# A change to a kernel

A Trainium2 kernel in raw Bass. Each change is traced through the code before it is run; then its result is given, and at the end why.

## The inputs

From the reference program:

~~~python
kernel_name = 'mk_hybrid_d1_jaxref_r8_ef65d2'
~~~

The reference program's inputs, by name, type and shape:

~~~text
L0_attn_a_x: float32 [4, 512, 128]
L0_attn_a_w_qkv: float32 [128, 384]
L0_attn_a_b_qkv: float32 [384]
L0_attn_a_w_proj: float32 [128, 128]
L0_attn_a_b_proj: float32 [128]
L0_attn_b_Wq: float32 [128, 128]
L0_attn_b_bq: float32 [128]
L0_attn_b_Wd: float32 [128, 32]
L0_attn_b_bd: float32 [32]
L0_attn_b_Wu: float32 [32, 256]
L0_attn_b_bu: float32 [256]
L0_attn_b_Wo: float32 [128, 128]
L0_attn_b_bo: float32 [128]
L0_ffn_wqkv: float32 [2, 128, 1536]
L0_ffn_q_scale: float32 [2, 64]
L0_ffn_k_scale: float32 [2, 64]
L0_ffn_wo: float32 [2, 512, 128]
L0_ffn_ln_g: float32 [2, 128]
L0_ffn_ln_b: float32 [2, 128]
L0_ffn_w1: float32 [2, 128, 682]
L0_ffn_b1: float32 [2, 682]
L0_ffn_w2: float32 [2, 341, 128]
L0_ffn_b2: float32 [2, 128]
~~~

## The kernel

This version passes the check below. Parts that the changes do not touch are left out, as marked.

~~~python
from contextlib import ExitStack
import numpy as np
import concourse.bass as bass
from concourse import mybir
F32 = mybir.dt.float32
F32R = mybir.dt.float32r
BF16 = mybir.dt.bfloat16
ACT = mybir.ActivationFunctionType
ALU = mybir.AluOpType
AX_X = mybir.AxisListType.X
P = 128
T = 512
NB = 2
BANKS = 8
HA, DA = 16, 8
# ... lines 16 to 18 left out
HW, DW, WIN = 8, 64, 64
PAIRS = HW // 2
SPAN = P + WIN
HID = 341
# ... lines 23 to 26 left out
_WIDTHS = [("ident", P), ("mean", P), ("cosq", T), ("sinq", T), ("cosk", T), ("sink", T),
# ... lines 28 to 38 left out
def constants():
# ... lines 40 to 45 left out
    col("mean")[:] = 1.0 / P
# ... lines 47 to 51 left out
    scale = base[None, :] ** ((t - T // 2) / np.float32(WIN // 2))[:, None]
    freqs, scale = (np.concatenate([a, a], -1).T for a in (freqs, scale))
    cos, sin = np.cos(freqs), np.sin(freqs)
    sin = sin * np.where(np.arange(DW) < DW // 2, -1, 1)[:, None]
    for name, table in (("cosq", cos * scale), ("sinq", sin * scale), ("cosk", cos / scale), ("sink", sin / scale)):
# ... lines 57 to 98 left out
def build(nc, a, out):
    x_d = a["L0_attn_a_x"]
    B = x_d.shape[0]
    with ExitStack() as top:
        def sb(name, shape, dt=F32, ctx=top):
            return ctx.enter_context(nc.sbuf_tensor(name, shape, dt))
        psum = top.enter_context(nc.psum_tensor("psum", [P, BANKS, T], F32))
        const = sb("const", [P, CONST_COLS])
        constb = sb("constb", [P, CONSTB_COLS], BF16)
        spread_w = sb("spread_w", [P, SPREAD_COLS], F32R)
        X = sb("X", [P, NB, T])
        Y = sb("Y", [P, NB, T])
        H = sb("H", [P, NB, T])
        eps = sb("eps", [P, 1])
        wa = sb("wa", [P, 3 * P])
        wpa = sb("wpa", [P, P])
        bqk = sb("bqk", [P, 3])
        bpa = sb("bpa", [P, 1])
        wq_b = sb("wq_b", [P, P])
        bq_b = sb("bq_b", [P, 1])
        wd_b = sb("wd_b", [P, 32])
        bd_b = sb("bd_b", [32, 1])
        wu_b = sb("wu_b", [33, 2 * P])
        wo_b = sb("wo_b", [P, P])
        bo_b = sb("bo_b", [P, 1])
        wqkv = sb("wqkv", [P, 3 * T])
        wo = sb("wo", [P, PAIRS, P])
        w1 = sb("w1", [P, 2 * HID])
        w2 = sb("w2", [P, 3, P])
        b1 = sb("b1", [P, 6])
        vecs = sb("vecs", [P, 3])
        qks = sb("qks", [P, 4])
        def cst(name, lo=0, n=None):
            s, e = CONST[name]
            return const[:, s + lo:e if n is None else s + lo + n]
        def cstb(name, lo=0, n=None):
            s, e = CONSTB[name]
            return constb[:, s + lo:e if n is None else s + lo + n]
        ident, mean_w = cst("ident"), cst("mean")
        def load_layer(sp, layer, sem):
            def row(name):
# ... lines 140 to 145 stand in the diff
                *((b1[0:w, 3 * part + i:3 * part + i + 1],
                   row("L0_ffn_b1")[:, HID * part + lo:HID * part + lo + w].rearrange("a (p c) -> (a p) c", c=1))
                  for part in range(2) for i, (lo, w) in enumerate(HID_BLOCKS)),
                (vecs[:, 0:1], row("L0_ffn_ln_g").rearrange("a (p c) -> (a p) c", c=1)),
                (vecs[:, 1:2], row("L0_ffn_ln_b").rearrange("a (p c) -> (a p) c", c=1)),
                (vecs[:, 2:3], row("L0_ffn_b2").rearrange("a (p c) -> (a p) c", c=1)),
            ):
                sp.dma_start(dst, src).then_inc(sem, 16)
                n += 16
            return n
        def load_layer_attention(sp, layer, sem):
# ... lines 157 to 164 stand in the diff
                    pieces.append((qks[DW * h:DW * h + DW, at:at + 1], v))
                    for s in range(2):
                        dst = DW * h + 32 * s
                        pieces.append((qks[dst:dst + 32, at + 2:at + 3], v[32 * (1 - s):32 * (1 - s) + 32, :]))
            for dst, src in pieces:
                sp.dma_start(dst, src).then_inc(sem, 16)
                n += 16
            return n
        parts_d = nc.dram_tensor("parts", [NB, 2, 3, P, T], BF16).ap()
        minus_ones = nc.dram_tensor("minus_ones", [1, HA, T], BF16).ap()
        s = Phase(nc, "load")
        casting = ExitStack()
        constb_f = casting.enter_context(nc.sbuf_tensor("constb_f", [P, CONSTB_COLS + SPREAD_COLS], F32))
        minus = casting.enter_context(nc.sbuf_tensor("minus", [HA, T], BF16))
        block = nc.Block()
        with block:
            @block.vector
            def _(dve):
                nc.vector.memset(minus[:, :], -1.0).then_inc(s("minus"), 1)
                dve.wait_ge(s("tables"), 16)
                nc.vector.tensor_copy(constb[:, :], constb_f[:, 0:CONSTB_COLS]).then_inc(s("tables_cast"), 1)
                nc.vector.tensor_copy(spread_w[:, :], constb_f[:, CONSTB_COLS:]).then_inc(s("tables_cast"), 1)
            @block.sync
            def _(sp):
                n = 0
                sp.dma_start(constb_f[:, :], a["constb"]).then_inc(s("tables"), 16)
                sp.wait_ge(s("minus"), 1)
                sp.dma_start(minus_ones[0], minus[:, :]).then_inc(s("loaded"), 16)
                n += 16
                wu = a["L0_attn_b_Wu"].rearrange("r (h c d) -> c r h d", c=2, d=DA)
                bu = a["L0_attn_b_bu"].rearrange("(o h c d) -> c o h d", o=1, c=2, d=DA)
                def column(v):
                    return v.rearrange("(p c) -> p c", c=1)
                for dst, src in (
                    (const[:, :], a["const"]),
                    (wa[:, :], a["L0_attn_a_w_qkv"]), (wpa[:, :], a["L0_attn_a_w_proj"]),
                    *((bqk[:, i:i + 1], column(a["L0_attn_a_b_qkv"][P * i:P * i + P])) for i in range(3)),
                    (bpa[:, :], column(a["L0_attn_a_b_proj"])),
                    (wq_b[:, :], a["L0_attn_b_Wq"]), (bq_b[:, :], column(a["L0_attn_b_bq"])),
                    (wd_b[:, :], a["L0_attn_b_Wd"]), (bd_b[:, :], column(a["L0_attn_b_bd"])),
                    (wu_b[0:32, 0:P].rearrange("r (h d) -> r h d", d=DA), wu[0]),
                    (wu_b[0:32, P:2 * P].rearrange("r (h d) -> r h d", d=DA), wu[1]),
                    (wu_b[32:33, 0:P].rearrange("r (h d) -> r h d", d=DA), bu[0]),
                    (wu_b[32:33, P:2 * P].rearrange("r (h d) -> r h d", d=DA), bu[1]),
                    (wo_b[:, :], a["L0_attn_b_Wo"]), (bo_b[:, :], column(a["L0_attn_b_bo"])),
# ... lines 210 to 216 stand in the diff
            def _(pool):
                nc.gpsimd.memset(eps[:, :], LN_EPS).then_inc(s("eps"), 1)
                pool.wait_ge(s("eps"), 1)
        s.close()
        casting.close()
        g = Kept()
        g.psum, g.X, g.Y, g.H, g.eps, g.cst = psum, X, Y, H, eps, cst
        g.cstb, g.ident, g.mean_w, g.x_d, g.wa, g.wpa = cstb, ident, mean_w, x_d, wa, wpa
        g.bqk, g.bpa, g.wq_b, g.bq_b, g.wd_b, g.bd_b = bqk, bpa, wq_b, bq_b, wd_b, bd_b
# ... lines 226 to 231 stand in the diff
                feed_forward(nc, g, layer, 0)
            attention_b(nc, g)
            with nc.Fori(0, 2) as layer:
                feed_forward(nc, g, layer, 1)
            store(nc, g, out, pair)
def shift_dve(nc, s, g, n):
    nc.vector.tensor_copy(g.H[0:64, n, :], g.Y[0:64, n, :])
    nc.vector.tensor_copy(g.H[64:P, n, 1:T], g.Y[64:P, n, 0:T - 1])
    nc.vector.memset(g.H[64:P, n, 0:1], 0.0).then_inc(s("shifted"), 1)
def attention_a(nc, a, g, pair):
    psum, X, Y, eps, cst, ident, mean_w = g.psum, g.X, g.Y, g.eps, g.cst, g.ident, g.mean_w
    wa, wpa, bqk, bpa, x_d, parts_d = g.wa, g.wpa, g.bqk, g.bpa, g.x_d, g.parts_d
    with ExitStack() as ctx:
        def sb(name, shape, dt=F32):
            return ctx.enter_context(nc.sbuf_tensor(name, shape, dt))
        QS = sb("QS", [P, NB, HA, T], BF16)
        KS = sb("KS", [P, NB, HA, T], BF16)
        VA = sb("VA", [P, NB, 4, HA, 16])
        OC = sb("OC", [P, NB, 4, T])
        with ExitStack() as prep:
            def sp_(name, shape, dt=F32):
                return prep.enter_context(nc.sbuf_tensor(name, shape, dt))
            XT = sp_("XT", [P, NB, 4, P])
            XC = sp_("XC", [P, NB, T])
            SQ = sp_("SQ", [P, NB, T])
            SD = sp_("SD", [P, NB, T])
            RS = sp_("RS", [P, NB, T])
            QF = sp_("QF", [P, NB, 2, T])
            PRT = sp_("PRT", [P, NB, 2, 3, T], BF16)
            R1 = sp_("R1", [P, NB, 2, T])
            s = Phase(nc, "a1")
            block = nc.Block()
            with block:
                @block.sync
                def _(sp):
                    for n in range(NB):
                        src = x_d[bass.ds(pair * NB + n, 1)].rearrange("a (t p) d -> p (a t) d", p=P)
                        sp.dma_start(XT[:, n, :, :], src).then_inc(s(f"x_loaded{n}"), 16)
                    for n in range(NB):
                        for w in range(2):
                            sp.wait_ge(s("split"), 2 * n + w + 1)
                            sp.dma_start(parts_d[n, w].rearrange("c (p) t -> p c t", p=P),
                                         PRT[:, n, w, :, :]).then_inc(s(f"parts_out{n}{w}"), 16)
                    sp.wait_ge(s("stacks_zero"), NB * 3)
                    for n in range(NB):
                        for w, dst in ((0, QS), (1, KS)):
                            sp.wait_ge(s(f"parts_out{n}{w}"), 16)
                            for i in range(3):
                                for j in range(3):
                                    part, slot = (i, 3 * i + j) if w == 0 else (j, 3 * i + j)
                                    src = parts_d[n, w, part].rearrange("(h d) t -> d h t", d=DA)
                                    sp.dma_start(dst[DA * slot:DA * slot + DA, n, :, :], src)\
                                      .then_inc(s("stacked"), 16)
                    for n in range(NB):
                        sp.dma_start(KS[GUARD_ROW:GUARD_ROW + 1, n, :, :],
                                     g.minus_ones).then_inc(s("stacked"), 16)
                    sp.wait_ge(s("stacked"), 16 * (NB * 2 * SLOTS + NB))
# ... lines 289 to 369 left out
        with ExitStack() as main:
# ... lines 371 to 382 left out
            with block:
                @block.tensor
                def _(pe):
                    def scores(unit, j):
# ... lines 387 to 429 left out
                    for u in range(LAG):
                        for j in range(2):
                            scores(u, j)
                    turn_maxima(0)
                    for u in range(UNITS):
                        ahead = u + LAG < UNITS
                        if ahead:
                            scores(u + LAG, 0)
# ... lines 438 to 440 left out
                        if ahead:
                            scores(u + LAG, 1)
# ... lines 443 to 470 left out
                def _(sp):
                    for u in range(UNITS):
                        n, h = where(u)
                        sp.wait_ge(s("row_made"), u + 1)
                        for j in range(2):
                            sp.dma_start(QS[GUARD_ROW:GUARD_ROW + 1, n, h + j, :], MROW[j:j + 1, u % 4, :])\
                              .then_inc(s(f"row_in{u % 4}"), 16)
                @block.scalar
                def _(act):
# ... lines 480 to 483 left out
                    for u in range(UNITS):
                        for j in range(2):
# ... lines 486 to 488 left out
                            for half in range(2):
                                i = head * 2 + half
                                act.wait_ge(s("scored_by_key"), i + 1)
                                nc.scalar.activation(PT[:, head % 8, 2 * half:2 * half + 2, :],
                                                     psum[:, SLOT[i % 2][0]:SLOT[i % 2][1] + 1, :], ACT.Exp,
                                                     scale=float(DA) ** -0.5).then_inc(s("exped"), 1)
# ... lines 495 to 498 left out
        with ExitStack() as tail:
# ... lines 500 to 506 left out
            with block:
# ... lines 508 to 527 left out
                def _(dve):
# ... lines 529 to 541 left out
                                                       scalar=bpa[:, 0:1], in1=X[:, n, :],
                                                       op0=ALU.add, op1=ALU.add).then_inc(s("x_new"), 1)
                    norm_dve(nc, dve, s, g, bufs)
                    for n in range(NB):
                        dve.wait_ge(s("y_new"), n + 1)
                        shift_dve(nc, s, g, n)
            s.close()
def ln_buffers(alloc):
    return {k: alloc("ln_" + k, [P, NB, T]) for k in ("centered", "squared", "sd", "recip")}
def norm_pe(nc, pe, s, g, b):
    psum, X, mean_w = g.psum, g.X, g.mean_w
    for n in range(NB):
        pe.wait_ge(s("x_new"), n + 1)
        nc.tensor.matmul(psum[:, 4 * n, :], mean_w, X[:, n, :], start=True, stop=True).then_inc(s("ln_mean"), 1)
    for n in range(NB):
        pe.wait_ge(s("ln_squared"), n + 1)
        nc.tensor.matmul(psum[:, 4 * n + 3, :], mean_w, b["squared"][:, n, :], start=True, stop=True)\
          .then_inc(s("ln_var"), 1)
def norm_act(nc, act, s, g, b):
    psum, eps = g.psum, g.eps
    for n in range(NB):
        act.wait_ge(s("ln_centered"), n + 1)
        nc.scalar.activation(b["squared"][:, n, :], b["centered"][:, n, :], ACT.Square).then_inc(s("ln_squared"), 1)
    for n in range(NB):
        act.wait_ge(s("ln_var"), n + 1)
        nc.scalar.activation(b["sd"][:, n, :], psum[:, 4 * n + 3, :], ACT.Sqrt, bias=eps[:, 0:1])\
          .then_inc(s("ln_sd"), 1)
def norm_dve(nc, dve, s, g, b):
    psum, X, Y = g.psum, g.X, g.Y
    for n in range(NB):
        dve.wait_ge(s("ln_mean"), n + 1)
        nc.vector.tensor_tensor(b["centered"][:, n, :], X[:, n, :], psum[:, 4 * n, :], ALU.subtract)\
          .then_inc(s("ln_centered"), 1)
    for n in range(NB):
        dve.wait_ge(s("ln_sd"), n + 1)
        nc.vector.reciprocal(b["recip"][:, n, :], b["sd"][:, n, :]).then_inc(s("ln_recip"), 1)
        dve.wait_ge(s("ln_recip"), n + 1)
# ... lines 579 to 601 stand in the diff
    wqkv, wo, w1, w2, b1, vecs, qks = g.wqkv, g.wo, g.w1, g.w2, g.b1, g.vecs, g.qks
    BLOCKS = 2 * PAIRS
    SQUARES = 6
    plan = feed_forward_schedule()
    order = []
    for stage, *i in plan:
        if stage == "project":
            order += [("main", *i), ("rot", *i)]
        elif stage == "ssq" and i[1] == 0:
            order += [("ssq", i[0])]
        elif stage in ("value", "wo", "mean", "var", "w2"):
            order += [(stage, *i)]
        elif stage == "spread":
            order += [("spread", i[0], 2 * i[1] + w) for w in range(2)]
        elif stage in ("scores", "by_key"):
            order += [(stage, *i, j, half) for j in range(2) for half in range(2)]
        elif stage == "sums":
            order += [("den", *i), ("num", *i)]
        elif stage == "w1":
            order += [("gate", *i), ("up", *i)]
    at = {use: i for i, use in enumerate(order)}
    def bank(*use):
        return at[use] % BANKS
    def last_read(use):
        kind, *i = use
        if kind in ("main", "rot"):
            return "rotated", BLOCKS * i[0] + i[1] + 1
        if kind == "value":
            return "v_copied", 4 * i[0] + i[1] + 1
        if kind == "spread":
            return "qk_ready", BLOCKS * i[0] + i[1] + 1
        if kind in ("scores", "by_key"):
            return "maxed" if kind == "scores" else "exped", 4 * i[0] + 2 * i[1] + i[2] + 1
        if kind in ("gate", "up"):
            return "hidden", 3 * i[0] + i[1] + 1
        return {"ssq": "sd", "den": "den_refined", "num": "o_ready", "wo": "y_mid", "mean": "ln_centered",
                "var": "ln_sd", "w2": "y_new"}[kind], i[0] + 1
    with ExitStack() as ctx:
        def sb(name, shape, dt=F32):
            return ctx.enter_context(nc.sbuf_tensor(f"f{call}_{name}", shape, dt))
        WR = sb("WR", [P, 2 * T])
        QZ = sb("QZ", [P, NB, HW, T])
        QB = sb("QB", [P, NB, HW, T], BF16)
        K = sb("K", [P, NB, PAIRS, T])
        KB = sb("KB", [P, NB, PAIRS, WIN + T], BF16)
        V = sb("V", [P, NB, 4, T])
        O = sb("O", [P, NB, PAIRS, T])
        SQ = sb("SQ", [P, SQUARES, T])
        R = sb("R", [P, T])
        RH = sb("RH", [P, T], F32R)
        RL = sb("RL", [P, T], F32R)
        MIX = sb("MIX", [P, 2, 2, T])
        PT = sb("PT", [P, 4, 4 * SPAN])
        M = sb("M", [P, 4, 4])
        D = sb("D", [P, 4, 4, P], BF16)
        RD = sb("RD", [P, 2, T])
        def centered(n):
            return K[:, n, 0, :]
        def ln_squared(n):
            return K[:, n, 1, :]
        def ln_sd(n):
            return K[:, n, 2, :]
        def hidden(n, part, blk):
            return QZ[:, n, 3 * part + blk, :]
        s = Phase(nc, f"f{call}")
        block = nc.Block()
# ... lines 668 to 680 stand in the diff
                for n in range(NB):
                    for j in range(2):
                        other = slice(DW * (1 - j), DW * (1 - j) + DW)
                        nc.gpsimd.memset(QZ[other, n, j:HW:2, :], 0.0).then_inc(s("zeroed"), 1)
                        pool.wait_ge(s("zeroed"), 3 * n + j + 1)
                    nc.gpsimd.memset(KB[:, n, :, 0:WIN], 0.0).then_inc(s("zeroed"), 1)
                    pool.wait_ge(s("zeroed"), 3 * n + 3)
                for stage, *i in plan:
                    if stage == "project":
                        n, b = i
                        pool.wait_ge(s("rotated"), BLOCKS * n + b + 1)
                        dst = K[:, n, b // 2, :] if b % 2 else O[:, n, b // 2, :]
                        nc.gpsimd.tensor_tensor(dst, MIX[:, b % 2, 0, :], MIX[:, b % 2, 1, :], ALU.add)\
                          .then_inc(s("rotation_added"), 1)
                    elif stage == "scores":
                        for j in range(2):
                            head = 2 * i[0] + j
                            pool.wait_ge(s("maxed"), 2 * head + 2)
                            if head >= 4:
                                pool.wait_ge(s("by_key"), 2 * (head - 4) + 2)
                            nc.gpsimd.tensor_tensor(
                                D[:, head % 4, :, :],
                                cstb("ident")[:, None, :].to_broadcast([P, 4, P]),
                                M[:, head % 4, :, None].to_broadcast([P, 4, P]), ALU.mult).then_inc(s("diag"), 1)
            @block.tensor
            def _(pe):
                def take(*use):
                    i = at[use]
                    if i >= BANKS:
                        name, value = last_read(order[i - BANKS])
                        pe.wait_ge(s(name), value)
                    return psum[:, i % BANKS, :]
                def project(n, b):
                    col = P * (PAIRS * (b % 2) + b // 2)
                    nc.tensor.matmul(take("main", n, b), wqkv[:, col:col + P], H[:, n, :],
                                     start=True, stop=True).then_inc(s("main"), 1)
# ... lines 717 to 720 left out
                def ssq(n, part):
                    if part == 0:
                        take("ssq", n)
                        blocks = range(0, SQUARES)
                    else:
                        blocks = range(SQUARES, BLOCKS)
                    dst = psum[:, bank("ssq", n), :]
                    pe.wait_ge(s("squared"), BLOCKS * n + blocks[-1] + 1)
# ... lines 729 to 734 left out
                    last.then_inc(s("ssq"), 1)
                def value(n, t):
                    nc.tensor.matmul(take("value", n, t), H[:, n, P * t:P * t + P], wqkv[:, 2 * T:3 * T],
                                     start=True, stop=True).then_inc(s("value"), 1)
                def spread(n, c):
                    pe.wait_ge(s("norm_split"), n + 1)
                    for w in range(2):
                        dst = take("spread", n, 2 * c + w)
                        rows = g.spread_w[:, P * (2 * c + w):P * (2 * c + w) + P]
                        nc.tensor.matmul(dst, rows, RH[:, :], start=True, stop=False)
                        nc.tensor.matmul(dst, rows, RL[:, :], start=False, stop=True).then_inc(s("spread"), 1)
                def scores(i):
                    n, c = i // PAIRS, i % PAIRS
                    pe.wait_ge(s("cast"), BLOCKS * n + 2 * c + 2)
                    for j in range(2):
                        for half in range(2):
                            dst = take("scores", i, j, half)
# ... lines 752 to 758 left out
                            last.then_inc(s("scores"), 1)
                def by_key(i):
                    n, c = i // PAIRS, i % PAIRS
                    for j in range(2):
                        head = 2 * i + j
                        pe.wait_ge(s("diag"), head + 1)
                        for half in range(2):
                            dst = take("by_key", i, j, half)
# ... lines 767 to 771 left out
                                                 QZ[:, n, 2 * c + j, P * tile:P * tile + width],
                                                 start=True, stop=False)
                                nc.tensor.matmul(part, cstb("ident"), cstb("mask_k", 0, width),
                                                 start=False, stop=False)
                                diag = D[:, head % 4, :, :].rearrange("p a b -> p (a b)")
                                last = nc.tensor.matmul(part, cstb("minus1"), diag[:, P * tile:P * tile + width],
                                                        start=False, stop=True)
                            last.then_inc(s("by_key"), 1)
                def sums(i):
                    n, c = i // PAIRS, i % PAIRS
                    pe.wait_ge(s("exped"), 4 * i + 4)
                    for kind in ("den", "num"):
                        dst = take(kind, i)
                        for tile in range(4):
                            width = min(SPAN, T - P * tile)
                            for j in range(2):
                                weights = (V[:, n, tile, DW * (2 * c + j):DW * (2 * c + j) + DW] if kind == "num"
                                           else cst("ones"))
                                last = nc.tensor.matmul(
                                    dst[DW * j:DW * j + DW, P * tile:P * tile + width], weights,
                                    PT[:, (2 * i + j) % 4, SPAN * tile:SPAN * tile + width],
                                    start=(tile == 0), stop=(tile == 3), skip_group_check=True)
                        last.then_inc(s(kind), 1)
                for stage, *i in plan:
                    if stage == "project":
                        project(*i)
                    elif stage == "ssq":
                        ssq(*i)
                    elif stage == "value":
                        value(*i)
                    elif stage == "spread":
                        spread(*i)
                    elif stage == "scores":
                        scores(*i)
                    elif stage == "by_key":
                        by_key(*i)
                    elif stage == "sums":
# ... lines 809 to 814 stand in the diff
                            last = nc.tensor.matmul(dst, wo[:, c, :], O[:, n, c, :], start=(c == 0),
                                                    stop=(c == PAIRS - 1))
                        last.then_inc(s("wo"), 1)
                    elif stage == "mean":
                        n = i[0]
                        pe.wait_ge(s("shifted"), 2 * n + 1)
                        nc.tensor.matmul(take("mean", n), g.mean_w, H[:, n, :], start=True, stop=True)\
                          .then_inc(s("mean"), 1)
                    elif stage == "var":
                        n = i[0]
                        pe.wait_ge(s("ln_squared"), n + 1)
                        nc.tensor.matmul(take("var", n), g.mean_w, ln_squared(n), start=True, stop=True)\
                          .then_inc(s("var"), 1)
                    elif stage == "w1":
                        n, blk = i
                        lo, w = HID_BLOCKS[blk]
                        pe.wait_ge(s("ln_done"), n + 1)
                        for kind, first in (("gate", HID), ("up", 0)):
                            nc.tensor.matmul(take(kind, n, blk)[0:w, :], w1[:, first + lo:first + lo + w],
                                             H[:, n, :], start=True, stop=True).then_inc(s(kind), 1)
                    elif stage == "w2":
                        n = i[0]
                        dst = take("w2", n)
                        for blk, (lo, w) in enumerate(HID_BLOCKS):
                            pe.wait_ge(s("hidden"), 3 * n + blk + 1)
                            last = nc.tensor.matmul(dst, w2[0:w, blk, :], hidden(n, 1, blk)[0:w, :],
                                                    start=(blk == 0), stop=(blk == 2))
                        last.then_inc(s("w2"), 1)
            @block.scalar
            def _(act):
                for stage, *i in plan:
                    if stage == "project":
                        n, b = i
                        act.wait_ge(s("main"), BLOCKS * n + b + 1)
                        if n or b >= SQUARES:
                            act.wait_ge(s("ssq"), 2 * n + 1 if b >= SQUARES else 2 * n)
                        nc.scalar.activation(SQ[:, b % SQUARES, :], psum[:, bank("main", n, b), :], ACT.Square)\
                          .then_inc(s("squared"), 1)
                    elif stage == "ssq" and i[1] == 1:
                        n = i[0]
                        act.wait_ge(s("ssq"), 2 * n + 2)
                        if n:
                            act.wait_ge(s("norm_split"), n)
                        nc.scalar.activation(R[:, :], psum[:, bank("ssq", n), :], ACT.Sqrt).then_inc(s("sd"), 1)
                        nc.scalar.preload_act_table_set(EXP_AND_LN)
                    elif stage == "value":
                        n, t = i
                        act.wait_ge(s("value"), 4 * n + t + 1)
                        nc.scalar.activation(V[:, n, t, :], psum[:, bank("value", n, t), :], ACT.Copy)\
                          .then_inc(s("v_copied"), 1)
                    elif stage == "by_key":
                        i = i[0]
                        for j in range(2):
                            if i >= 2:
                                act.wait_ge(s("num"), i - 1)
                            for half in range(2):
                                act.wait_ge(s("by_key"), 4 * i + 2 * j + half + 1)
                                width = SPAN + min(SPAN, T - P * (2 * half + 1))
                                nc.scalar.activation(
                                    PT[:, (2 * i + j) % 4, 2 * SPAN * half:2 * SPAN * half + width],
                                    psum[:, bank("by_key", i, j, half), 0:width], ACT.Exp, scale=8.0)\
                                  .then_inc(s("exped"), 1)
                    elif stage == "sums":
                        i = i[0]
                        act.wait_ge(s("den"), i + 1)
                        if i >= 2:
                            act.wait_ge(s("o_ready"), i - 1)
                        nc.scalar.activation(RD[:, i % 2, :], psum[:, bank("den", i), :], ACT.Ln)\
                          .then_inc(s("den_log"), 1)
                        act.wait_ge(s("den_log"), i + 1)
                        nc.scalar.activation(RD[:, i % 2, :], RD[:, i % 2, :], ACT.Exp, scale=-1.0)\
                          .then_inc(s("den_recip"), 1)
                    elif stage == "mean":
                        n = i[0]
                        act.wait_ge(s("ln_centered"), n + 1)
                        nc.scalar.activation(ln_squared(n), centered(n), ACT.Square).then_inc(s("ln_squared"), 1)
                    elif stage == "var":
                        n = i[0]
                        act.wait_ge(s("var"), n + 1)
                        nc.scalar.activation(ln_sd(n), psum[:, bank("var", n), :], ACT.Sqrt,
                                             bias=eps[:, 0:1]).then_inc(s("ln_sd"), 1)
                        if n == 0:
                            nc.scalar.preload_act_table_set(EXP_AND_LN)
# ... lines 898 to 903 stand in the diff
            @block.vector
            def _(dve):
                heads = wqkv[:, 0:2 * T].rearrange("p (h s d) -> p h s d", s=2, d=DW // 2)
                swapped = WR[:, :].rearrange("p (h s d) -> p h s d", s=2, d=DW // 2)
                for part in range(2):
                    last = nc.vector.tensor_copy(swapped[:, :, part, :], heads[:, :, 1 - part, :])
                last.then_inc(s("swapped"), 1)
                def rotate(n, b):
                    i, w = BLOCKS * n + b, b % 2
                    if i >= 2:
                        dve.wait_ge(s("rotation_added"), i - 1)
                    dve.wait_ge(s("squared"), i + 1)
                    nc.vector.scalar_tensor_tensor(
                        out=MIX[:, b % 2, 0, :], in0=psum[:, bank("main", n, b), :], scalar=qks[:, w:w + 1],
                        in1=cst("cosk" if w else "cosq"), op0=ALU.mult, op1=ALU.mult)
                    dve.wait_ge(s("rot"), i + 1)
                    nc.vector.scalar_tensor_tensor(
                        out=MIX[:, b % 2, 1, :], in0=psum[:, bank("rot", n, b), :], scalar=qks[:, w + 2:w + 3],
                        in1=cst("sink" if w else "sinq"), op0=ALU.mult, op1=ALU.mult).then_inc(s("rotated"), 1)
                def norm(n):
                    dve.wait_ge(s("sd"), n + 1)
                    nc.vector.tensor_scalar(R[:, :], R[:, :], 1e-12, None, ALU.max).then_inc(s("clipped"), 1)
                    dve.wait_ge(s("clipped"), n + 1)
                    nc.vector.reciprocal(R[:, :], R[:, :]).then_inc(s("norm_recip"), 1)
                    dve.wait_ge(s("norm_recip"), n + 1)
                    if n:
                        dve.wait_ge(s("spread"), BLOCKS * n)
                    nc.vector.tensor_copy(RH[:, :], R[:, :]).then_inc(s("norm_high"), 1)
                    dve.wait_ge(s("norm_high"), n + 1)
                    nc.vector.tensor_tensor(RL[:, :], R[:, :], RH[:, :].bitcast(F32), ALU.subtract)\
                      .then_inc(s("norm_split"), 1)
                def normalise(n, c):
                    for w in range(2):
                        i = BLOCKS * n + 2 * c + w
                        dve.wait_ge(s("spread"), i + 1)
                        dve.wait_ge(s("rotation_added"), i + 1)
                        if i == 0:
                            dve.wait_ge(s("zeroed"), 3 * NB)
                        r = psum[:, bank("spread", n, 2 * c + w), :]
# ... lines 943 to 954 left out
                def maxima(i):
                    for j in range(2):
# ... lines 957 to 959 left out
                        for half in range(2):
                            dve.wait_ge(s("scores"), 2 * head + half + 1)
                            nc.vector.tensor_reduce(
                                M[:, head % 4, 2 * half:2 * half + 2],
                                psum[:, bank("scores", i, j, half), 0:2 * SPAN].rearrange("p (k x) -> p k x", k=2),
                                AX_X, ALU.max).then_inc(s("maxed"), 1)
                def divide(i):
                    n, c = i // PAIRS, i % PAIRS
                    dve.wait_ge(s("den_recip"), i + 1)
                    nc.vector.tensor_tensor(O[:, n, c, :], psum[:, bank("den", i), :], RD[:, i % 2, :],
                                            ALU.mult).then_inc(s("den_refined"), 1)
                    dve.wait_ge(s("den_refined"), i + 1)
                    nc.vector.scalar_tensor_tensor(out=RD[:, i % 2, :], in0=O[:, n, c, :], scalar=-2.0,
                                                   in1=RD[:, i % 2, :], op0=ALU.add, op1=ALU.mult)\
                      .then_inc(s("minus_recip"), 1)
                    dve.wait_ge(s("minus_recip"), i + 1)
                    dve.wait_ge(s("num"), i + 1)
                    nc.vector.tensor_tensor(O[:, n, c, :], psum[:, bank("num", i), :], RD[:, i % 2, :],
                                            ALU.mult).then_inc(s("o_ready"), 1)
                for stage, *i in plan:
                    if stage == "project":
                        rotate(*i)
                    elif stage == "norm":
                        norm(*i)
                    elif stage == "spread":
                        normalise(*i)
                    elif stage == "scores":
                        maxima(*i)
                    elif stage == "divide":
                        divide(*i)
                    elif stage == "wo":
                        n = i[0]
                        dve.wait_ge(s("wo"), n + 1)
                        nc.vector.tensor_tensor(Y[:, n, :], Y[:, n, :], psum[:, bank("wo", n), :], ALU.subtract)\
                          .then_inc(s("y_mid"), 1)
                        dve.wait_ge(s("y_mid"), n + 1)
                        shift_dve(nc, s, g, n)
                    elif stage == "mean":
                        n = i[0]
                        dve.wait_ge(s("mean"), n + 1)
                        nc.vector.tensor_tensor(centered(n), H[:, n, :], psum[:, bank("mean", n), :], ALU.subtract)\
# ... lines 1001 to 1006 stand in the diff
                        nc.vector.scalar_tensor_tensor(out=H[:, n, :], in0=centered(n), scalar=vecs[:, 0:1],
                                                       in1=ln_sd(n), op0=ALU.mult, op1=ALU.mult)\
                          .then_inc(s("ln_scaled"), 1)
                        dve.wait_ge(s("ln_scaled"), n + 1)
                        nc.vector.tensor_scalar(H[:, n, :], H[:, n, :], vecs[:, 1:2], None, ALU.add)\
                          .then_inc(s("ln_done"), 1)
                    elif stage == "w1":
                        n, blk = i
                        w = HID_BLOCKS[blk][1]
                        dve.wait_ge(s("up"), 3 * n + blk + 1)
                        dve.wait_ge(s("gated"), 3 * n + blk + 1)
                        nc.vector.scalar_tensor_tensor(
                            out=hidden(n, 1, blk)[0:w, :], in0=psum[0:w, bank("up", n, blk), :],
                            scalar=b1[0:w, blk:blk + 1], in1=hidden(n, 0, blk)[0:w, :],
                            op0=ALU.add, op1=ALU.mult).then_inc(s("hidden"), 1)
                    elif stage == "w2":
                        n = i[0]
                        dve.wait_ge(s("w2"), n + 1)
                        nc.vector.scalar_tensor_tensor(out=Y[:, n, :], in0=psum[:, bank("w2", n), :],
                                                       scalar=vecs[:, 2:3], in1=Y[:, n, :],
                                                       op0=ALU.add, op1=ALU.add).then_inc(s("y_new"), 1)
                        dve.wait_ge(s("y_new"), n + 1)
                        shift_dve(nc, s, g, n)
        s.close()
def attention_b(nc, g):
    psum, X, Y, cst = g.psum, g.X, g.Y, g.cst
    with ExitStack() as ctx:
        def sb(name, shape, dt=F32):
            return ctx.enter_context(nc.sbuf_tensor("b_" + name, shape, dt))
        first = ln_buffers(lambda name, *rest: sb("1" + name, *rest))
        second = ln_buffers(lambda name, *rest: sb("2" + name, *rest))
        Q = sb("Q", [P, NB, T])
        NEG = sb("NEG", [P, NB, T])
        E = sb("E", [P, NB, T])
        LAT = sb("LAT", [33, NB, T])
        KT = sb("KT", [P, NB, 4, P])
# ... lines 1043 to 1050 left out
        with block:
# ... lines 1052 to 1059 left out
            def _(pe):
                norm_pe(nc, pe, s, g, first)
                for n in range(NB):
                    pe.wait_ge(s("y_new"), n + 1)
# ... lines 1064 to 1164 left out
        with block:
# ... lines 1166 to 1172 left out
            def _(dve):
# ... lines 1174 to 1176 left out
                for n in range(NB):
                    dve.wait_ge(s("y_new"), n + 1)
                    shift_dve(nc, s, g, n)
        s.close()
def store(nc, g, out, pair):
    psum, X, Y = g.psum, g.X, g.Y
    with ExitStack() as ctx:
# ... lines 1184 to 1186 left out
        with block:
# ... lines 1188 to 1205 left out
            def _(sp):
                for n in range(NB):
                    sp.wait_ge(s("copied"), n + 1)
                    dst = out[bass.ds(pair * NB + n, 1)].rearrange("a (t p) d -> p (a t) d", p=P)
                    sp.dma_start(dst, OUT[:, n, :, :]).then_inc(s("stored"), 16)
                sp.wait_ge(s("stored"), 16 * NB)
        s.close()
def kernel(**inputs):
# ... lines 1214 to 1216 left out
    arrays = {name: np.ascontiguousarray(a) for name, a in inputs.items()}
# ... lines 1218 to 1220 left out
    args = {name: nc.dram_tensor(name + "_dram", a.shape, mybir.dt.from_np(a.dtype), kind="ExternalInput").ap()
            for name, a in arrays.items()}
# ... lines 1223 to 1225 left out
    r = run_bass_kernel_spmd(nc, [{name + "_dram": a for name, a in arrays.items()}], core_ids=[0])
    return r.results[0]["out_dram"]
~~~

## The check

Each version is built for the chip and then run in the instruction-level simulator with its race detector on. The run must end, and the outputs must be finite and agree with the reference within bounds. A version can fail by a data race, a semaphore race, a deadlock, NaN or inf, wrong values, a read of memory that it has not written, or a refusal by the build. The simulator fills memory that was never written with NaN and refuses most reads of bytes that still belong to an earlier tile.

## Change 1, to the kernel above

~~~diff
--- before.py
+++ after.py
@@ -140,6 +140,7 @@
                 return a[name][bass.ds(layer, 1)]
             n = 0
             for dst, src in (
+                (wo[:, :, :], row("L0_ffn_wo").rearrange("a (c p) n -> p (a c) n", p=P)),
                 (w1[:, :], row("L0_ffn_w1").rearrange("a p n -> (a p) n")),
                 (w2[:, 0:2, :], row("L0_ffn_w2")[:, 0:256, :].rearrange("a (c p) n -> p (a c) n", p=P)),
                 (w2[0:HID - 256, 2, :], row("L0_ffn_w2")[:, 256:HID, :].rearrange("a p n -> (a p) n")),
@@ -157,8 +158,7 @@
             def row(name):
                 return a[name][bass.ds(layer, 1)]
             n = 0
-            pieces = [(wqkv[:, :], row("L0_ffn_wqkv").rearrange("a p n -> (a p) n")),
-                      (wo[:, :, :], row("L0_ffn_wo").rearrange("a (c p) n -> p (a c) n", p=P))]
+            pieces = [(wqkv[:, :], row("L0_ffn_wqkv").rearrange("a p n -> (a p) n"))]
             for at, name in ((0, "L0_ffn_q_scale"), (1, "L0_ffn_k_scale")):
                 v = row(name).rearrange("a (p c) -> (a p) c", c=1)
                 for h in range(2):
@@ -210,7 +210,6 @@
                 ):
                     sp.dma_start(dst, src).then_inc(s("loaded"), 16)
                     n += 16
-                n += load_layer(sp, 0, s("loaded"))
                 n += load_layer_attention(sp, 0, s("loaded"))
                 sp.wait_ge(s("loaded"), n)
             @block.gpsimd
@@ -226,6 +225,7 @@
         g.wu_b, g.wo_b, g.bo_b, g.wqkv, g.wo, g.w1 = wu_b, wo_b, bo_b, wqkv, wo, w1
         g.w2, g.b1, g.vecs, g.qks, g.load_layer, g.load_layer_attention = w2, b1, vecs, qks, load_layer, load_layer_attention
         g.parts_d, g.minus_ones, g.spread_w = parts_d, minus_ones, spread_w
+        g.LATE_WEIGHTS = 16 * 13
         with nc.Fori(0, B // NB) as pair:
             attention_a(nc, a, g, pair)
             with nc.Fori(0, 2) as layer:
@@ -579,23 +579,23 @@
         nc.vector.tensor_tensor(Y[:, n, :], b["centered"][:, n, :], b["recip"][:, n, :], ALU.mult)\
           .then_inc(s("y_new"), 1)
 def feed_forward_schedule():
-    plan = [("project", 0, b) for b in range(6)] + [("ssq", 0, 0)]
-    plan += [("project", 0, 6), ("project", 0, 7), ("ssq", 0, 1)]
-    plan += [("value", 0, t) for t in range(4)]
-    plan += [("norm", 0), ("project", 1, 0), ("project", 1, 1)]
-    plan += [("spread", 0, 0), ("spread", 0, 1), ("scores", 0)]
-    plan += [("scores", 1), ("project", 1, 2), ("by_key", 0), ("spread", 0, 2)]
-    plan += [("scores", 2), ("project", 1, 3), ("project", 1, 4), ("by_key", 1), ("spread", 0, 3), ("sums", 0)]
-    plan += [("scores", 3), ("divide", 0), ("project", 1, 5), ("by_key", 2), ("ssq", 1, 0),
-             ("project", 1, 6), ("project", 1, 7), ("sums", 1), ("ssq", 1, 1)]
-    plan += [("divide", 1), ("value", 1, 0), ("value", 1, 1), ("by_key", 3), ("norm", 1),
-             ("value", 1, 2), ("value", 1, 3), ("sums", 2), ("spread", 1, 0), ("spread", 1, 1), ("divide", 2), ("scores", 4)]
-    plan += [("scores", 5), ("sums", 3), ("by_key", 4), ("spread", 1, 2), ("divide", 3)]
-    plan += [("scores", 6), ("wo", 0), ("by_key", 5), ("spread", 1, 3), ("sums", 4), ("mean", 0)]
-    plan += [("scores", 7), ("divide", 4), ("by_key", 6), ("sums", 5), ("var", 0)]
-    plan += [("divide", 5), ("by_key", 7), ("scale", 0), ("sums", 6), ("divide", 6), ("sums", 7), ("w1", 0, 0),
-             ("divide", 7), ("w1", 0, 1), ("w1", 0, 2), ("w2", 0), ("wo", 1), ("mean", 1), ("var", 1), ("scale", 1)]
-    plan += [("w1", 1, blk) for blk in range(3)] + [("w2", 1)]
+    def each(stage, n, items):
+        return [(stage, n, i) for i in items]
+    plan = each("project", 0, range(6)) + [("ssq", 0, 0)] + each("project", 0, (6, 7)) + [("ssq", 0, 1)]
+    plan += each("value", 0, range(4)) + [("norm", 0)] + each("project", 1, (0, 1))
+    plan += each("spread", 0, (0, 1)) + [("project", 1, 2), ("scores", 0), ("spread", 0, 2)]
+    plan += [("scores", 1), ("project", 1, 3), ("by_key", 0), ("spread", 0, 3)]
+    plan += [("scores", 2), ("project", 1, 4), ("by_key", 1), ("project", 1, 5), ("sums", 0), ("divide", 0)]
+    plan += [("scores", 3), ("ssq", 1, 0), ("project", 1, 6), ("project", 1, 7), ("ssq", 1, 1), ("norm", 1),
+             ("by_key", 2), ("sums", 1), ("divide", 1)]
+    plan += each("value", 1, range(4)) + [("spread", 1, 0), ("by_key", 3), ("spread", 1, 1), ("scores", 4),
+                                          ("sums", 2), ("divide", 2)]
+    plan += [("scores", 5), ("spread", 1, 2), ("by_key", 4), ("sums", 3), ("divide", 3)]
+    plan += [("scores", 6), ("spread", 1, 3), ("by_key", 5), ("wo", 0), ("sums", 4), ("divide", 4)]
+    plan += [("scores", 7), ("mean", 0), ("by_key", 6), ("sums", 5), ("var", 0), ("divide", 5)]
+    plan += [("by_key", 7), ("scale", 0), ("sums", 6), ("divide", 6), ("sums", 7)] + each("w1", 0, (0, 1))
+    plan += [("divide", 7), ("wo", 1), ("w1", 0, 2), ("mean", 1), ("w2", 0), ("var", 1), ("scale", 1)]
+    plan += each("w1", 1, range(3)) + [("w2", 1)]
     return plan
 def feed_forward(nc, g, layer, call):
     psum, Y, H, eps, cst, cstb = g.psum, g.Y, g.H, g.eps, g.cst, g.cstb
@@ -668,13 +668,12 @@
         with block:
             @block.sync
             def _(sp):
+                loads = g.load_layer(sp, layer, s("weights"))
+                assert loads == g.LATE_WEIGHTS
                 sp.wait_ge(s("value"), 4 * NB)
                 sp.wait_ge(s("swapped"), 1)
-                sp.wait_ge(s("wo"), NB)
+                sp.wait_ge(s("rotated"), BLOCKS * NB)
                 loads = g.load_layer_attention(sp, 1 - layer, s("next_layer"))
-                sp.wait_ge(s("w2"), NB)
-                sp.wait_ge(s("y_new"), NB)
-                loads += g.load_layer(sp, 1 - layer, s("next_layer"))
                 sp.wait_ge(s("next_layer"), loads)
             @block.gpsimd
             def _(pool):
@@ -809,6 +808,7 @@
                         sums(*i)
                     elif stage == "wo":
                         n = i[0]
+                        pe.wait_ge(s("weights"), g.LATE_WEIGHTS)
                         pe.wait_ge(s("o_ready"), PAIRS * (n + 1))
                         dst = take("wo", n)
                         for c in range(PAIRS):
@@ -898,6 +898,7 @@
                     elif stage == "w1":
                         n, blk = i
                         w = HID_BLOCKS[blk][1]
+                        act.wait_ge(s("weights"), g.LATE_WEIGHTS)
                         act.wait_ge(s("gate"), 3 * n + blk + 1)
                         nc.scalar.activation(hidden(n, 0, blk)[0:w, :], psum[0:w, bank("gate", n, blk), :],
                                              ACT.Gelu, bias=b1[0:w, 3 + blk:4 + blk]).then_inc(s("gated"), 1)
@@ -1001,6 +1002,7 @@
                           .then_inc(s("ln_centered"), 1)
                     elif stage == "scale":
                         n = i[0]
+                        dve.wait_ge(s("weights"), g.LATE_WEIGHTS)
                         dve.wait_ge(s("ln_sd"), n + 1)
                         nc.vector.reciprocal(ln_sd(n), ln_sd(n)).then_inc(s("ln_recip"), 1)
                         dve.wait_ge(s("ln_recip"), n + 1)
~~~

### Trace

1. The hunks in order.
 - `load_layer` gains a piece that writes `wo`.
 - `load_layer_attention` loses the `wo` piece.
 - The load phase drops `load_layer(sp, 0, ...)`.
 - `g.LATE_WEIGHTS = 16 * 13` is new.
 - `feed_forward_schedule` is rewritten. This changes the PE, ACT, DVE and Pool order, and the bank numbers through `order`.
 - The sync block issues `load_layer` for the current layer on a new semaphore `weights`. It replaces the `wo` wait by `rotated >= BLOCKS * NB` and drops the late load with its `w2` and `y_new` waits.
 - New waits on `weights` appear in PE `wo`, ACT `w1` and DVE `scale`.

2. The count of `load_layer` pieces: `wo`, `w1`, two of `w2` make 4; `b1` gives 2 x 3 = 6; `vecs` gives 3. The total is 13, so n = 208 = 16 * 13 and the assertion holds. All waiters ask for the full total. The Trainium skill warns that an intermediate DMA count does not tell which bytes have landed; a wait for the sum of all 13 increments leaves none outstanding. This closes.

3. Does any reader of the late weights run before its wait?
 - PE reads `wo` after its own new wait. It reads `w1` and `w2` after `("wo", 0)` in the plan, and the PE stream follows that plan.
 - ACT reads `b1` after its wait in `w1`.
 - DVE first reads `vecs` in `("scale", 0)`, after its wait. `b1` in DVE `w1` and `vecs[:, 2:3]` in `w2` come later in the plan.
 
 All readers are covered. The previous call's readers belong to an earlier `Block` and end with it. The initial load now leaves `wo`, `w1`, `w2`, `b1` and `vecs` unwritten, but `feed_forward` with `layer` 0 writes them before use.

4. Does the next layer's attention load overwrite something in use? It writes `wqkv` and `qks`. `wqkv` is read by `main` matmuls, by `value` and by the `swapped` copies. `rotated >= 16` means all sixteen blocks passed `main` and `rot`, and `value >= 8` and `swapped >= 1` cover the rest. `qks` is read only in `rotate`, whose second instruction carries the increment; the first precedes it in DVE's strict FIFO. Dropping the `wo` wait is matched by `wo` leaving that list. This closes.

5. Rewritten plan, first part, for single buffers. `("norm", 1)` rewrites `RH` and `RL`, and waits `spread >= BLOCKS * 1` = 8. The plan emits spread (0,0) to (0,3), two each, so 8, all before `("norm", 1)`. ACT's second write of `R` waits `norm_split >= 1`, and norm 0 came first. `RD` and `PT` are guarded by `o_ready` and `num` counts; sums and divides run 0 to 7 in order, so those counts keep their meaning.

6. Banks, first trips. Projects 0 to 5 use order indices 0 to 11, `ssq 0` is index 12 (bank 4), projects 6 and 7 use 13 to 16, and values use 17 to 20. Index 20 reuses bank 4 and waits `sd >= 1`, which ACT supplies after `("ssq", 0, 1)`, already issued by PE. In the middle, `("scores", 3)` is preceded by `num 0`, `den 0`, the two uses of project (1,5) and the four of `by_key 1`. Its four takes wait on `exped` for `by_key 1`, which ACT can supply. No cycle appears here. The ranges in lines left out are not needed for this.

7. Shared buffers late in the plan. `centered(0)` is `K[:, 0, 0, :]`, taken here as last read by scores and by_key for i up to 3. `("mean", 0)` comes after `("by_key", 5)`, and DVE writes `centered` only after `mean` completes on the in-order PE. `hidden(0, ...)` reuses `QZ[:, 0]`, and gates follow `by_key 3`. `("wo", 0)` waits `o_ready >= 4`; divides 0 to 3 precede it. These close.

8. Counts that presume an interleaving of n = 0 and n = 1 need checking, since the tail order moved. The PE line in `mean` is `pe.wait_ge(s("shifted"), 2 * n + 1)`. `shift_dve` ends with a single `.then_inc(s("shifted"), 1)`, and in this phase DVE calls it in the `wo` stage and the `w2` stage.
 - Old tail: `("w2", 0), ("wo", 1), ("mean", 1)`. Increments in order: wo 0 gives 1, w2 0 gives 2, wo 1 gives 3. `mean 1` asks for 3 and is met.
 - New tail: `("divide", 7), ("wo", 1), ("w1", 0, 2), ("mean", 1), ("w2", 0), ("var", 1)`. Increments: wo 0 gives 1, wo 1 gives 2, and w2 0 would give 3.
 
 Can `mean 1` still reach 3?

9. Following it: PE issues `("wo", 1)`, then `("w1", 0, 2)`, then stops at `shifted >= 3` for `("mean", 1)`. The value stands at 2. The third increment sits in DVE's `("w2", 0)`, behind `dve.wait_ge(s("w2"), n + 1)`. The `w2` matmuls are issued by PE only after `("mean", 1)`. DVE also meets `("mean", 1)` first and waits `mean >= 2`, which PE has not produced. So PE waits for DVE and DVE waits for PE.

10. Is there another source of `shifted`? The phase is made by `Phase(nc, f"f{call}")`, and the sync, Pool and ACT code printed for this block does not increment it. Only the two `shift_dve` calls do. With `("mean", 0)` the wait is 1, met by wo 0, so execution gets as far as `("mean", 1)` on the first pair and layer. No choice of timing changes the order of either stream.

11. The remaining tail: `("scale", 1)` after `("var", 1)` and the w1 and w2 stages for n = 1 are never reached. ACT stalls as well, at `("mean", 1)`, on `ln_centered >= 2`. Sync finishes its own loads, since its waits on `value`, `swapped` and `rotated` are met earlier.

12. Weighing: the moved weights, semaphores and buffers close on the printed lines. The one fault is the `2 * n + 1` threshold, which assumes `w2 0` before `wo 1`, while the new plan puts `("w2", 0)` after `("mean", 1)`. It is certain on every schedule, in the first feed-forward call. The forecast is a deadlock between PE and DVE with `shifted` at 2 against a wait for 3.

Verdict before the run: it deadlocks (chance of passing: 3 in 100).

### Result

The version deadlocked.

~~~text
DeadlockException: Deadlock detected!
simulate(): machine quiescent with 13 timeline(s) still parked — deadlock:
  Core 0: PE waits for DVE, DVE waits for PE.
  The program has branches, so an instruction said to be still to come may never run.
  Core 0: PE is stuck at I-2659 (EventSemaphore, just before kernel.py:821): f0_shifted (Sem186) is 2 and must be >= 3. DVE I-3188 (Memset, kernel.py:240) adds 1 on each pass of its loop, and DVE is stuck in that loop at I-3252; 3 more instructions would add to it.
  Core 0: DVE is stuck at I-3252 (TensorTensor, kernel.py:1001): f0_mean (Sem187) is 1 and must be >= 2. PE I-2515 (Matmult, kernel.py:821) a
~~~

## Trying a fix

Steps 8 and 9 found this fault: the message's f0_shifted at 2 against 3 and f0_mean at 1 against 2 are their two waits at ("mean", 1). The new order has two prior increments, so the threshold must be n + 1; moving w2 back would undo the schedule.

~~~diff
--- before.py
+++ after.py
@@ -818,5 +818,5 @@
                     elif stage == "mean":
                         n = i[0]
-                        pe.wait_ge(s("shifted"), 2 * n + 1)
+                        pe.wait_ge(s("shifted"), n + 1)
                         nc.tensor.matmul(take("mean", n), g.mean_w, H[:, n, :], start=True, stop=True)\
                           .then_inc(s("mean"), 1)
~~~

The waits become 1 and 2, met by the shifts of wo 0 and wo 1. The third increment follows the w2 matmuls, which PE issues after mean 1, so it cannot satisfy that wait early. The remaining takes ask for hidden, y_mid, ln_centered and y_new counts that the new tail supplies in order. The residual risk is a race or wrong value in the tail or in a later phase that the deadlock hid. Chance of passing: 89 in 100.

The patched version passed the check.

The run confirms that the deadlock is gone and that the rest of the tail raises no simulator fault; the patched version was not run on a chip. The patch cures the fault, adds no order and gives up no part of the change. The cause overstates with "moving w2 back would undo the schedule": that would undo one placement in the tail. Other printed waits on `shifted` that need mending: none.

## Why change 1 failed

The deciding rule is in the code: each engine runs its own stream in order, so the increments that a wait counts must be able to come without passing that wait, and they must include one that shows the work on the data that it guards complete. Before the change, `("w2", 0)` stood ahead of `("wo", 1)` and `("mean", 1)`, which protected the same line. The Trainium skill's page on debugging hangs lists unsatisfiable waits as a cause, so a chip would hang too (not run).

The trace in hindsight. The forecast of a deadlock was right. Steps 8 and 9 decided it, and step 10's claim that the phase has no other source of `shifted` agrees with the message.

Recounted, and holding: 13 pieces and 208; `ssq` at index 12 and index 20 on bank 4; 8 spreads before norm 1; the eight uses before scores 3.

Step 7's "last read by scores and by_key" rests partly on left-out matmul lines and is wrong about scores, whose matmuls read `QB` and `KB`; only by_key reads `K` there, and the step's conclusion stands. Step 12's "assumes `w2 0` before `wo 1`" asks too much: the threshold 3 is met in either order of the two, as long as both stand ahead of `("mean", 1)`. The stop at mean 1 does not by itself settle all about the moved weights in steps 2 to 4; the patched version's pass supports them in the simulator only.

To carry over. When a change reorders a static schedule, recount every wait on a counter that several stages raise, such as the one for `2 * n + 1`, against the new order of those increments.
